# Spreading the FP4 weight decoding over more attention steps, with the sync engine's queue reordered to match and the FFN's transposes spaced out

A Trainium2 kernel in raw Bass, reviewed for correctness before it was run.

## The reference

~~~python
import numpy as np
import jax
import jax.numpy as jnp
def _softmax(x, axis=-1):
    return jax.nn.softmax(x, axis=axis)
def _gelu(x):
    return jax.nn.gelu(x, approximate=True)
def _silu(x):
    return jax.nn.silu(x)
def _sigmoid(x):
    return jax.nn.sigmoid(x)
def _layernorm(x, axis=-1, eps=1e-05):
    m = jnp.mean(x, axis=axis, keepdims=True)
    v = jnp.var(x, axis=axis, keepdims=True)
    return (x - m) / jnp.sqrt(v + eps)
def _scatter_add(tgt, idx, src, axis=0):
    return tgt.at[idx].add(src)
def _segment_sum(src, seg, n):
    return jax.ops.segment_sum(src, seg, n)
kernel_name = 'mk_flamingo_gated_d1_seqx_r4_eae122'
def setup_inputs(seed: int=0):
    np.random.seed(seed)
    _w = jnp.asarray
    def _rec_inputs():
        import jax
        import jax.numpy as jnp
        _rk = jax.random.key(seed)
        x = -0.000125 + 0.9999 * jax.random.normal(jax.random.fold_in(_rk, 1), (16, 100, 512), jnp.float32)
        _lenS = 100 - jax.random.randint(jax.random.fold_in(_rk, 7), (16,), 0, max(1, 100 // 4) + 1, jnp.int32)
        _lenS2 = 361 - jax.random.randint(jax.random.fold_in(_rk, 8), (16,), 0, max(1, 361 // 4) + 1, jnp.int32)
        _ctx_2048P = jax.random.normal(jax.random.fold_in(_rk, 11), (16, 16, 512), jnp.float32)
        _ctx_2048c = jax.random.dirichlet(jax.random.fold_in(_rk, 511), 0.3 * jnp.ones((16,), jnp.float32), (16, 361))
        _ctx_2048t = jnp.einsum('bsk,bkd->bsd', _ctx_2048c, _ctx_2048P)
        _ctx_2048t = _ctx_2048t * jax.lax.rsqrt(jnp.mean(jnp.square(_ctx_2048t)) + 1e-12) * 0.953939
        ctx_2048 = -0.000514642 + 1.00011 * (_ctx_2048t + 0.3 * jax.random.normal(jax.random.fold_in(_rk, 611), (16, 361, 512), jnp.float32))
        _validS = jnp.arange(100)[None, :] < _lenS[:, None]
        _validS2 = jnp.arange(361)[None, :] < _lenS2[:, None]
        _causal = jnp.tril(jnp.ones((100, 100), dtype=bool))
        mask_BxS2_bk0 = jnp.logical_not(jnp.broadcast_to(_validS2[:, :], (16, 361)))
        _g = jax.random.normal(jax.random.fold_in(_rk, 9001), (2, 1), jnp.float32)
        _g = jnp.sign(_g) * jnp.maximum(jnp.abs(_g), 1.0) + (_g == 0) * 1.0
        g_xattn = _g[0]
        g_ffn = _g[1]
        return (x, ctx_2048, mask_BxS2_bk0, g_xattn, g_ffn)
    x, ctx_2048, mask_BxS2_bk0, g_xattn, g_ffn = _rec_inputs()
    def _L0_xattn_setup():
        import jax, jax.numpy as jnp
        import numpy as np
        H = 512
        NH = 16
        HD = H // NH
        EPS = 1e-06
        def rmsnorm(x, w, eps=EPS):
            var = jnp.mean(x * x, axis=-1, keepdims=True)
            return x * jax.lax.rsqrt(var + eps) * w
        key = jax.random.key(seed)
        ks = jax.random.split(key, 9)
        B, L, M = (4, 1024, 64)
        s = 1.0 / np.sqrt(H)
        return {'hidden_states': jax.random.normal(ks[0], (B, L, H), dtype=jnp.float32), 'memory_tokens': jax.random.normal(ks[1], (B, M, H), dtype=jnp.float32), 'memory_mask': jax.random.randint(ks[2], (B, M), 0, 2).astype(bool), 'norm_w': jnp.ones((H,), dtype=jnp.float32), 'wq': jax.random.normal(ks[3], (H, H), dtype=jnp.float32) * s, 'wk': jax.random.normal(ks[4], (H, H), dtype=jnp.float32) * s, 'wv': jax.random.normal(ks[5], (H, H), dtype=jnp.float32) * s, 'wo': jax.random.normal(ks[6], (H, H), dtype=jnp.float32) * s, 'wg': jax.random.normal(ks[7], (H, H), dtype=jnp.float32) * s}
    _L0_xattn_all = _L0_xattn_setup()
    _L0_xattn_in = {k: v for k, v in _L0_xattn_all.items() if k in ('norm_w', 'wq', 'wk', 'wv', 'wo', 'wg')}
    del _L0_xattn_all
    def _L0_ffn_setup():
        import jax, jax.numpy as jnp
        import numpy as np
        _FP4_LUT = jnp.array([0.0, 0.5, 1.0, 1.5, 2.0, 3.0, 4.0, 6.0, -0.0, -0.5, -1.0, -1.5, -2.0, -3.0, -4.0, -6.0], dtype=jnp.float32)
        GROUP_SIZE = 128
        EPS = 1e-06
        def _dequant_fp4(packed_i32, scales_f16, group_size):
            out_f, in_p = packed_i32.shape
            w = packed_i32.astype(jnp.uint32)
            shifts = jnp.arange(8, dtype=jnp.uint32) * 4
            nib = w[:, :, None] >> shifts & jnp.uint32(15)
            vals = _FP4_LUT[nib.astype(jnp.int32)].reshape(out_f, in_p * 8)
            s = scales_f16.astype(jnp.float32).T
            s_full = jnp.repeat(s, group_size, axis=1)
            return vals * s_full
        key = jax.random.key(seed)
        k1, k2, k3, k4, k5 = jax.random.split(key, 5)
        B, S, H, I = (4, 512, 512, 1408)
        x = jax.random.normal(k1, (B, S, H), dtype=jnp.float32)
        gate_up_packed = jax.random.randint(k2, (2 * I, H // 8), 0, 2147483647, dtype=jnp.int32)
        gate_up_scales = jax.random.uniform(k3, (H // GROUP_SIZE, 2 * I), dtype=jnp.float32).astype(jnp.float16)
        down_packed = jax.random.randint(k4, (H, I // 8), 0, 2147483647, dtype=jnp.int32)
        down_scales = jax.random.uniform(k5, (I // GROUP_SIZE, H), dtype=jnp.float32).astype(jnp.float16)
        return {'x': x, 'gate_up_packed': gate_up_packed, 'gate_up_scales': gate_up_scales, 'down_packed': down_packed, 'down_scales': down_scales}
    _L0_ffn_all = _L0_ffn_setup()
    _L0_ffn_in = {k: v for k, v in _L0_ffn_all.items() if k in ('gate_up_packed', 'gate_up_scales', 'down_packed', 'down_scales')}
    del _L0_ffn_all
    return {'x': x, 'ctx_2048': ctx_2048, 'mask_BxS2_bk0': mask_BxS2_bk0, 'g_xattn': g_xattn, 'g_ffn': g_ffn, 'L0_xattn_norm_w': _L0_xattn_in['norm_w'], 'L0_xattn_wq': _L0_xattn_in['wq'], 'L0_xattn_wk': _L0_xattn_in['wk'], 'L0_xattn_wv': _L0_xattn_in['wv'], 'L0_xattn_wo': _L0_xattn_in['wo'], 'L0_xattn_wg': _L0_xattn_in['wg'], 'L0_ffn_gate_up_packed': _L0_ffn_in['gate_up_packed'], 'L0_ffn_gate_up_scales': _L0_ffn_in['gate_up_scales'], 'L0_ffn_down_packed': _L0_ffn_in['down_packed'], 'L0_ffn_down_scales': _L0_ffn_in['down_scales']}
def reference(x, ctx_2048, mask_BxS2_bk0, g_xattn, g_ffn, L0_xattn_norm_w, L0_xattn_wq, L0_xattn_wk, L0_xattn_wv, L0_xattn_wo, L0_xattn_wg, L0_ffn_gate_up_packed, L0_ffn_gate_up_scales, L0_ffn_down_packed, L0_ffn_down_scales):
    import jax
    import jax.numpy as jnp
    def _L0_xattn_ref(hidden_states, memory_tokens, memory_mask, norm_w, wq, wk, wv, wo, wg):
        import jax, jax.numpy as jnp
        import numpy as np
        H = 512
        NH = 16
        HD = H // NH
        EPS = 1e-06
        def rmsnorm(x, w, eps=EPS):
            var = jnp.mean(x * x, axis=-1, keepdims=True)
            return x * jax.lax.rsqrt(var + eps) * w
        B, L, C = hidden_states.shape
        M = memory_tokens.shape[1]
        scale = HD ** (-0.5)
        x = rmsnorm(hidden_states, norm_w)
        q = (x @ wq.T).reshape(B, L, NH, HD)
        k = (memory_tokens @ wk.T).reshape(B, M, NH, HD)
        v = (memory_tokens @ wv.T).reshape(B, M, NH, HD)
        attn = jnp.einsum('blhd,bmhd->bhlm', q, k) * scale
        attn = jnp.where(memory_mask[:, None, None, :], attn, -jnp.inf)
        attn = jax.nn.softmax(attn, axis=-1)
        attn = jnp.nan_to_num(attn, nan=0.0)
        out = jnp.einsum('bhlm,bmhd->blhd', attn, v).reshape(B, L, C)
        out = out @ wo.T
        gate = jax.nn.sigmoid(x @ wg.T)
        return gate * out
    def _L0_ffn_ref(x, gate_up_packed, gate_up_scales, down_packed, down_scales):
        import jax, jax.numpy as jnp
        import numpy as np
        _FP4_LUT = jnp.array([0.0, 0.5, 1.0, 1.5, 2.0, 3.0, 4.0, 6.0, -0.0, -0.5, -1.0, -1.5, -2.0, -3.0, -4.0, -6.0], dtype=jnp.float32)
        GROUP_SIZE = 128
        EPS = 1e-06
        def _dequant_fp4(packed_i32, scales_f16, group_size):
            out_f, in_p = packed_i32.shape
            w = packed_i32.astype(jnp.uint32)
            shifts = jnp.arange(8, dtype=jnp.uint32) * 4
            nib = w[:, :, None] >> shifts & jnp.uint32(15)
            vals = _FP4_LUT[nib.astype(jnp.int32)].reshape(out_f, in_p * 8)
            s = scales_f16.astype(jnp.float32).T
            s_full = jnp.repeat(s, group_size, axis=1)
            return vals * s_full
        I = gate_up_packed.shape[0] // 2
        w_gu = _dequant_fp4(gate_up_packed, gate_up_scales, GROUP_SIZE)
        w_down = _dequant_fp4(down_packed, down_scales, GROUP_SIZE)
        gate_up = jnp.einsum('bsh,oh->bso', x, w_gu)
        gate, up = (gate_up[..., :I], gate_up[..., I:])
        h = jax.nn.silu(gate) * up
        y = jnp.einsum('bsi,hi->bsh', h, w_down)
        rms = jnp.sqrt(jnp.mean(y * y, axis=-1, keepdims=True) + EPS)
        return y / rms
    x = x + jnp.tanh(g_xattn[0]) * _L0_xattn_ref(_layernorm(x, axis=-1), ctx_2048, mask_BxS2_bk0, L0_xattn_norm_w, L0_xattn_wq, L0_xattn_wk, L0_xattn_wv, L0_xattn_wo, L0_xattn_wg)
    x = x + jnp.tanh(g_ffn[0]) * _L0_ffn_ref(_layernorm(x, axis=-1), L0_ffn_gate_up_packed, L0_ffn_gate_up_scales, L0_ffn_down_packed, L0_ffn_down_scales)
    return x
_drawn_inputs = setup_inputs
def setup_inputs(seed=0):
    import zlib
    import numpy as np
    out = dict(_drawn_inputs(seed))
    spreads = {'L0_xattn_norm_w': (1.0, 0.2)}
    factors = {}
    for name, (base, spread) in spreads.items():
        noise = np.random.default_rng([zlib.crc32(name.encode()), seed]).standard_normal(out[name].shape)
        drawn = base * np.exp(spread * noise) if base else spread * noise
        out[name] = jnp.asarray(drawn.astype(out[name].dtype))
    for name, factor in factors.items():
        out[name] = (out[name] * factor).astype(out[name].dtype)
    return out
~~~

## The kernel before

This version passed the check below.

Parts that the change does not touch are left out, as marked.

~~~python
from contextlib import ExitStack
import numpy as np
import concourse.bass as bass
from concourse import mybir
F32, F32R, BF16, F16 = mybir.dt.float32, mybir.dt.float32r, mybir.dt.bfloat16, mybir.dt.float16
I32, I16, U8 = mybir.dt.int32, mybir.dt.int16, mybir.dt.uint8
ALU = mybir.AluOpType
ACT = mybir.ActivationFunctionType
AXIS_X = mybir.AxisListType.X
B, L, D = 16, 100, 512
M = 361
HEADS, HD = 16, 32
KT = D // 128
NB = 4
GROUPS = B // NB
GT = NB * L
HG = 4
HPG = HEADS // HG
TAIL = 96
KC = NB * TAIL
CHUNK = 128
CHUNKS = KC // CHUNK
STEPS = HEADS
SEGMENTS = (((0, 96, 0), (96, 32, 1)), ((0, 64, 0), (64, 64, 1)), ((0, 32, 0), (32, 32, 1), (64, 64, 1)))
VW = HD + 2
HALF = D // 2
VALUES_SET = 2 + sum(len(rows) for rows in SEGMENTS)
FF = 1408
FT = FF // 128
TOKENS = B * L
TG = 320
FGROUPS = TOKENS // TG
ROWS = (128, 128, 64)
OTILES = tuple(min(128, TOKENS - n) for n in range(0, TOKENS, 128))
RING = 2 * TG
TILES_BESIDE = [[n for n, rows in enumerate(OTILES) if TG * (j - 1) < 128 * n + rows <= TG * j] for j in range(FGROUPS + 1)]
FP4_UNIT = 16384.0
MASKED = 1e30
KINDS = "uduudu"
PIECES = len(KINDS) * (GROUPS - 1)
UP_PIECES, DOWN_PIECES = KINDS.count("u") * (GROUPS - 1), KINDS.count("d") * (GROUPS - 1)
LEFT = [sum(1 if k == "u" else 2 for k in KINDS[:q]) for q in range(len(KINDS) + 1)]
LN_EPS, RMS_EPS = 1e-5, 1e-6
def build(nc, x, ctx_tail, ctx_full, mask, mask_tail, g_xattn, g_ffn, norm_w, wq, wk, wv, wo, wg,
          packed, gu_scales, dn_scales, identity, shifts, x1_dram, gu_dram, dn_dram, out):
    es = ExitStack()
    with es:
        def sem(name):
            return es.enter_context(nc.semaphore(name))
        def sb(stack, name, shape, dt):
            return stack.enter_context(nc.sbuf_tensor(name, shape, dt))
# ... lines 52 to 122 left out
        bank = [es.enter_context(nc.psum_tensor(f"bank{i}", [128, 512], F32)) for i in range(8)]
        PJ, SC, PT, PV = bank[0:2], bank[2:6], bank[6], bank[7]
        FLAGS = bank[7]
# ... lines 126 to 150 left out
        s_pv, s_inv, s_on = sem("attn_ready"), sem("inverse_ready"), sem("attn_normed")
        s_gate, s_gated, s_x1 = sem("gate_ready"), sem("gated_ready"), sem("x1_ready")
        f_load, f_ctxhi, f_ctx, f_bias = sem("full_loaded"), sem("full_ctx_hi"), sem("full_ctx_split"), sem("full_bias")
        f_ln, f_pow, f_xn = sem("full_ln_chain"), sem("full_rstd"), sem("full_xn_ready")
# ... lines 155 to 164 left out
        s_scale, s_scaleb, s_shifted = sem("scale_cut"), sem("scale_last_bit"), sem("codes_shifted")
        s_dec, s_left, s_kept = sem("piece_decoded"), sem("piece_left"), [sem(f"piece_kept{s}") for s in range(2)]
        s_unit = sem("gate_up_scales_cast")
        s_wgu, s_wdn = [sem(f"gate_up_weight{t}") for t in range(FT)], sem("down_weights")
# ... lines 169 to 171 left out
        s_mt, s_mthi, s_mtlo = sem("mT_ready"), sem("mT_hi"), sem("mT_lo")
        s_gu, s_ea, s_ed = sem("gate_up_ready"), sem("group_scaled_act"), sem("group_scaled_dve")
        s_gate_sum, s_up_sum = sem("gate_summed"), sem("up_summed")
        s_tg, s_sg, s_h, s_hhi, s_hlo = (sem(n) for n in ("tanh_gate", "silu_gate", "hidden_ready", "hidden_hi", "hidden_lo"))
        s_dn, s_sq, s_ms, s_rr, s_cy, s_yo = (sem(n) for n in ("down_chunk", "y_squared", "mean_square", "rrms_ready", "coef_ready", "out_ready"))
        s_out = [sem(f"out_stored{s}") for s in range(2)]
        block = es.enter_context(nc.Block())
        HI, LO = 0, 1
        def wait_apart(engine, semaphore, value):
            engine.wait_ge(semaphore, value)
            engine.sem_inc(s_apart, 1)
        ROUND, TURNED = (2, 3, 4, 5, 0), bank[1]
        TURN_AT = (5, 6, 7)
        def product_bank(j, t, i, k):
            return bank[ROUND[(2 * KT * (FT * j + t) + KT * i + k) % len(ROUND)]]
        def ring(first, count):
            return slice(first % RING, first % RING + count)
        def chunks_beside(j, t):
            chunks = [(n, c) for n in TILES_BESIDE[j] for c in range(FT)]
            per = len(TILES_BESIDE[j])
            return chunks[per * t:per * t + per]
        def tiles_done(j, t):
            if t == 0:
                j, t = j - 1, FT
            return [n for n, c in chunks_beside(j, t - 1) if c == FT - 1] if j > 0 else []
        def phase_barrier(engine):
            engine.sem_inc(s_pa, 1)
            engine.wait_ge(s_pa, 5)
        PASSES = ((HI, HI), (HI, LO), (LO, HI))
        def product(out_ap, lhs, rhs, tiles):
            last = None
            for t in range(tiles):
                for p, (a, b) in enumerate(PASSES):
# ... lines 205 to 207 left out
        CYCLE = ["X0", "X1", "X2", "X3", "Q0", "K0", "T2", "A0", "A1", "A2", "Q1", "B0", "K1", "T3", "B1", "O0", "O1", "B2",
                 "Q2", "O2", "O3", "K2", "T0", "G0", "Q3", "K3", "G1", "T1", "G2", "G3"]
        OF_LAST = ("T2", "T3", "O0", "O1", "O2", "O3")
        SPLIT_JOBS = [n for n in CYCLE if n[0] in "XQKABT"]
        HEAD = ["X0", "X1", "X2", "X3", "Q0", "K0", "A0"]
        BESIDE = {0: ["Q1", "B0"], 1: ["K1", "T3", "B1"], 2: ["O0"], 3: ["O1", "B2"], 4: ["Q2", "O2"], 5: ["O3", "K2", "T0"],
                  6: ["G0"], 7: ["Q3"], 8: ["K3", "G1"], 9: ["T1", "G2"], 10: ["G3"], 11: ["X0", "X1"], 12: ["X2", "X3", "Q0"],
                  13: ["K0", "T2"], 14: ["A0"], 15: ["A1", "A2"]}
        LOOP_FROM, NEXT_FROM = 6, 11
        NORM_AT = {6: 0, 7: 1, 8: 2, 9: 3}
        CTX_AT = {9: (0, 1), 10: (2,), 11: (3,)}
        MASK_AT = 11
        AHEAD = 2
        SCORES_AT = 2
        PIECE_AT = {8 + q: q for q in range(len(KINDS))}
        STATS_AT, TURNED_AT = 12, {13: 0, 14: 1, 15: 2}
        FIRST_CYCLE = [n for n in CYCLE if n not in OF_LAST]
        LAST_CYCLE = [n for n in CYCLE if n in OF_LAST]
        SPLIT_OF_LAST = sum(n[0] == "T" for n in OF_LAST)
        def order(c):
            return {0: FIRST_CYCLE, GROUPS: LAST_CYCLE}.get(c, CYCLE) if isinstance(c, int) else CYCLE
        def job_bank(c, name):
            return PJ[order(c).index(name) % 2]
        def split_count(c, name):
            if isinstance(c, int) and c in (0, GROUPS):
                before = len(SPLIT_JOBS) * c - SPLIT_OF_LAST if c else 0
                return before + [n for n in order(c) if n in SPLIT_JOBS].index(name) + 1
            return len(SPLIT_JOBS) * c - SPLIT_OF_LAST + SPLIT_JOBS.index(name) + 1
        def exists(c, name):
            return not isinstance(c, int) or (1 <= c if name in OF_LAST else 0 <= c < GROUPS)
        def before_in_bank(c, name):
            at = order(c).index(name) - 2
            while at < 0:
                c = c - 1
                if isinstance(c, int) and c < 0:
                    return None
                at += len(order(c))
            return c, order(c)[at]
        def beside(g, i):
            jobs = [(g + 1 if i >= NEXT_FROM or n in OF_LAST and i > LOOP_FROM else g, n) for n in BESIDE[i]]
            return [job for job in jobs if exists(*job)]
        def step_ahead(g, i):
            g, i = (g, i + AHEAD) if i + AHEAD < STEPS else (g + 1, i + AHEAD - STEPS)
            return [(g, i)] if not isinstance(g, int) or g < GROUPS else []
        def scores_at(g, i):
            if i % HPG != SCORES_AT:
                return []
            g, hg = (g, i // HPG + 1) if i // HPG + 1 < HG else (g + 1, 0)
            return [(g, hg)] if not isinstance(g, int) or g < GROUPS else []
        def last_step(g, i):
# ... lines 258 to 265 left out
        FULL_JOBS = [f"V{c}" for c in range(CHUNKS)] + ["X"] + [f"{k}{hg}" for hg in range(HG) for k in "KQT"]
        def full_count(b, name):
            return len(FULL_JOBS) * b + FULL_JOBS.index(name) + 1
        SETUP = 8
        FJ, FO = bank[0], bank[1]
        @block.sync
        def _(sp):
            sp.dma_start(gates[:, 0:1], g_xattn.unsqueeze(0).broadcast_to([128, 1])).then_inc(s_gates, 16)
            sp.dma_start(gates[:, 1:2], g_ffn.unsqueeze(0).broadcast_to([128, 1])).then_inc(s_gates, 16)
            for b in range(NB):
                sp.dma_start(xn[:, b, :], x[b]).then_inc(s_x[b], 16)
            sp.dma_start(normw[:, :], norm_w).then_inc(s_normw, 16)
            def load_weight(name, w):
                sp.dma_start(raw[name][:, :, :], w.rearrange("(k p) n -> p k n", p=128)).then_inc(s_w[name], 16)
            def load_tail_mask(g):
                sp.dma_start(mraw[:, :], mask_tail[bass.ds(g, 1), :].broadcast_to([128, KC])).then_inc(s_mraw, 16)
            load_weight("wq", wq)
            sp.dma_start(ident[:, :], identity).then_inc(s_ident, 16)
            sp.dma_start(ctx_raw[:, :, :], ctx_tail[0]).then_inc(s_ctx, 16)
            load_weight("wk", wk)
            sp.dma_start(maskall[:, :], mask).then_inc(s_mask, 16)
            sp.dma_start(mraw[:, :], mask_tail[0:1, :].broadcast_to([128, KC])).then_inc(s_mraw, 16)
            load_weight("wv", wv)
            load_weight("wg", wg)
            load_weight("wo", wo)
            sp.dma_start(shift[:, :], shifts).then_inc(s_shift, 16)
            sp.dma_start(scale16[:, :], gu_scales).then_inc(s_scales, 16)
            def load_residual(g, b):
                sp.dma_start(xa[:, b % 2, :], x[bass.ds(NB * g + b, 1)].rearrange("o t d -> (o t) d")).then_inc(s_xa[b % 2], 16)
            def load_next(g):
                for b in range(NB):
                    sp.wait_ge(s_pj, split_count(g, f"X{b}"))
                    sp.dma_start(xn[:, b, :], x[bass.ds(NB * (g + 1) + b, 1)].rearrange("o t d -> (o t) d")).then_inc(s_x[b], 16)
                wait_apart(sp, s_ctxlo, KT * (g + 1))
                sp.dma_start(ctx_raw[:, :, :], ctx_tail[bass.ds(g + 1, 1)].rearrange("o p k c -> (o p) k c")).then_inc(s_ctx, 16)
                wait_apart(sp, s_mb, g + 1)
                load_tail_mask(g + 1)
            def outputs(g, last):
                for b in range(NB):
                    sp.wait_ge(s_x1, NB * g + b + 1)
                    sp.dma_start(x1_dram[bass.ds(NB * g + b, 1)].rearrange("o t d -> (o t) d"), gate[b][:, :])\
                      .then_inc(s_x1st[b], 16)
                    if b + 2 < NB:
                        load_residual(g, b + 2)
                    elif not last:
                        load_residual(g + 1, b - 2)
            def load_piece(g, q):
                sp.dma_start(words[q % 2][:, :], packed[bass.ds(len(KINDS) * g + q, 1), :, :].broadcast_to([4, 32, D]))\
                  .then_inc(s_words[q % 2], 16)
            def load_scales(g, q):
                d = KINDS[:q].count("d")
                sp.dma_start(scale[:, :], dn_scales[bass.ds(KINDS.count("d") * g + d, 1), :].broadcast_to([128, 2 * D]))\
                  .then_inc(s_dscale, 16)
            def keep_piece(g, q):
                for r in range(LEFT[q + 1] - LEFT[q]):
                    sp.wait_ge(s_left, LEFT[-1] * g + LEFT[q] + r + 1)
                    if KINDS[q] == "u":
                        to = gu_dram[bass.ds(KINDS.count("u") * g + KINDS[:q].count("u"), 1), :, :]
                    else:
                        to = dn_dram[bass.ds(2 * (KINDS.count("d") * g + KINDS[:q].count("d")) + r, 1), :, :]
                    s = (LEFT[q] + r) % 2
                    sp.dma_start(to.rearrange("o p c -> (o p) c"), left[s][:, :].bitcast(F32)).then_inc(s_kept[s], 16)
            def next_piece(g, q):
                if q + 2 < len(KINDS):
                    sp.wait_ge(s_dec, len(KINDS) * g + q + 1)
                    load_piece(g, q + 2)
                keep_piece(g, q)
                if KINDS[q] == "d" and "d" in KINDS[q + 1:]:
                    load_scales(g, KINDS.index("d", q + 1))
            def pieces_before(g):
                load_piece(g, 0)
                load_piece(g, 1)
                load_scales(g, KINDS.index("d"))
            def load_gate_up(tiles):
                for t in tiles:
                    sp.dma_start(wgu[t][:, :, :].rearrange("p k c -> p (k c)").bitcast(F32), gu_dram[t]).then_inc(s_wgu[t], 16)
            def load_down():
                for c in range(FT):
                    for half in range(2):
                        sp.dma_start(wdn[c][half][:, :].bitcast(F32), dn_dram[2 * (c // 2) + half, :, D * (c % 2):D * (c % 2) + D]).then_inc(s_wdn, 16)
            def all_kept():
                for s in range(2):
                    sp.wait_ge(s_kept[s], 16 * (1 + LEFT[-1] // 2 * (GROUPS - 1)))
            x1_flat = x1_dram.rearrange("b t d -> (b t) d")
            out_flat = out.rearrange("b t d -> (b t) d")
            def load_x1(j):
                sp.dma_start(xb[:, 0:2, :], x1_flat[bass.ds(TG * j, 256), :].rearrange("(m p) d -> p m d", p=128)).then_inc(s_xb, 16)
                sp.dma_start(xb[0:64, 2, :], x1_flat[bass.ds(TG * j + 256, 64), :]).then_inc(s_xb, 16)
            def full_loads(b):
                sp.dma_start(ctx_raw[:, :, 0:M], ctx_full[bass.ds(b, 1)].rearrange("o k p c -> p (o k) c")).then_inc(f_load, 16)
                sp.dma_start(xa[:, 0, :], x[bass.ds(b, 1)].rearrange("o t d -> (o t) d")).then_inc(f_load, 16)
                sp.dma_start(mraw[:, 0:M], mask[bass.ds(b, 1), :].broadcast_to([128, M])).then_inc(f_load, 16)
            def full_store(b):
                sp.wait_ge(f_x1, b + 1)
                sp.dma_start(x1_dram[bass.ds(b, 1)].rearrange("o t d -> (o t) d"), xa[:, 0, :]).then_inc(f_st, 16)
                sp.wait_ge(f_st, 16 * (b + 1))
            for s in range(2):
                sp.sem_inc(s_kept[s], 16)
            with sp.If(wants_full(sp)):
                sp.wait_ge(s_pjlo, len(HEAD))
                sp.wait_ge(s_mb, 1)
                full_loads(0)
                with sp.Fori(0, B - 1) as b:
                    full_store(b)
                    full_loads(b + 1)
                full_store(B - 1)
                with sp.Fori(0, GROUPS - 1) as g:
                    pieces_before(g)
                    for q in range(len(KINDS)):
                        next_piece(g, q)
                all_kept()
                phase_barrier(sp)
                load_gate_up(range(FT))
                load_x1(0)
                load_down()
            with sp.Else():
                for b in range(NB):
                    sp.sem_inc(s_x1st[b], 16)
                for b in range(2):
                    load_residual(0, b)
                load_next(0)
                with sp.Fori(0, GROUPS - 2) as g:
                    pieces_before(g)
                    for q in range(4):
                        next_piece(g, q)
                    load_next(g + 1)
                    for q in range(4, len(KINDS)):
                        next_piece(g, q)
                    outputs(g, False)
                pieces_before(GROUPS - 2)
                for q in range(len(KINDS)):
                    next_piece(GROUPS - 2, q)
                outputs(GROUPS - 2, False)
                all_kept()
                sp.wait_ge(s_ctxlo, KT * GROUPS)
                sp.wait_ge(s_pj, split_count(GROUPS - 1, "X3"))
                load_gate_up((5, 6))
                sp.wait_ge(s_pj, split_count(GROUPS - 1, "B2"))
                load_gate_up((0, 1, 2, 3, 4))
                sp.wait_ge(s_pj, split_count(GROUPS - 1, "K3"))
                load_gate_up((7, 8, 9, 10))
                sp.wait_ge(s_g, NB * GROUPS)
                for b in range(NB):
                    sp.wait_ge(s_x1st[b], 32)
                load_x1(0)
                load_down()
                outputs(GROUPS - 1, True)
                for b in range(NB):
                    sp.wait_ge(s_x1st[b], 16 * (GROUPS + 1))
            sp.sem_inc(s_stored, 1)
            def load_residual_tile(n):
                if n >= 2:
                    sp.wait_ge(s_yo, n - 1)
                sp.dma_start(xr[n % 2][0:OTILES[n], :], x1_flat[128 * n:128 * n + OTILES[n], :]).then_inc(s_xr[n % 2], 16)
            def store_tile(n):
                sp.wait_ge(s_yo, n + 1)
                sp.dma_start(out_flat[128 * n:128 * n + OTILES[n], :], yo[n % 2][0:OTILES[n], :]).then_inc(s_out[n % 2], 16)
            def next_x1(j):
                sp.wait_ge(s_mn, 3 * j)
# ... lines 425 to 429 left out
            for j in range(1, FGROUPS + 1):
                for n in TILES_BESIDE[j]:
                    if n == TILES_BESIDE[j][-1] and j + 2 < FGROUPS:
                        next_x1(j + 2)
                    store_tile(n)
                    if n + 2 < len(OTILES):
                        load_residual_tile(n + 2)
            for s in range(2):
                sp.wait_ge(s_out[s], 16 * len(OTILES[s::2]))
        @block.gpsimd
        def _(pool):
            nc.gpsimd.memset(halfpow[:, :], -0.5).then_inc(s_pconst, 1)
            nc.gpsimd.memset(ones[:, :], 1.0).then_inc(s_pconst, 1)
            def mask_bias(g):
                wait_apart(pool, s_mraw, 16 * (g + 1))
                if not isinstance(g, int) or g:
                    wait_apart(pool, s_sc, STEPS * g)
                nc.gpsimd.tensor_scalar(mb[:, :], mraw[:, :], 1.0, MASKED, ALU.subtract, ALU.mult).then_inc(s_mb, 1)
            def ctx_lo(g, k):
# ... lines 449 to 451 left out
            def layer_pow(g, b):
                pool.wait_ge(s_ln, 3 * (NB * g + b) + 3)
                nc.gpsimd.tensor_tensor(rstd[0:L, b:b + 1], var[0:L, b:b + 1], halfpow[0:L, b:b + 1], ALU.pow)\
                  .then_inc(s_pow, 1)
            def step(g, i, last=False):
                if last and i == STATS_AT:
                    ffn_rstd(0)
# ... lines 459 to 544 left out
        def _(act):
# ... lines 546 to 553 left out
            def ctx_hi(g, k):
                if k == 0:
                    act.wait_ge(s_ctx, 16 * (g + 1))
                    if not isinstance(g, int) or g:
                        act.wait_ge(s_pj, split_count(g - 1, "K3"))
                nc.scalar.activation(ctxT[HI][:, k, :], ctx_raw[:, k, :], ACT.Copy).then_inc(s_ctxhi, 1)
            def job_hi(c, name):
                n = int(name[1])
                src = job_bank(c, name)
                if name[0] == "G":
                    act.wait_ge(s_g, NB * c + n + 1)
                    if not isinstance(c, int) or c:
                        act.wait_ge(s_x1st[n], 16 * c + 16)
                    nc.scalar.activation(gate[n][:, :], src[0:L, :], ACT.Tanh, scale=0.5).then_inc(s_gate, 1)
                    return
                act.wait_ge(s_pj, split_count(c, name))
                if name[0] in "AB":
                    for first, count, blk in SEGMENTS[n]:
# ... lines 572 to 593 left out
            def probsT_hi(g, i):
# ... lines 595 to 598 left out
                nc.scalar.activation(pT[i % 2][HI][:, :, :].rearrange("k c t -> k (c t)"), PT[:, 0:CHUNKS * L],
                                     ACT.Copy).then_inc(s_pthi, 1)
            def step(g, i, last=False):
                probsT_hi(g, i)
                for ahead in step_ahead(g, i):
# ... lines 604 to 653 left out
            with act.If(wants_full(act)):
                act.wait_ge(s_vones, 2)
                job_hi(0, "A0")
                act.wait_ge(s_pjlo, len(HEAD))
                with act.Fori(0, B) as b:
                    act.wait_ge(f_load, 48 * b + 48)
# ... lines 660 to 675 left out
                    act.wait_ge(f_g, b + 1)
                    nc.scalar.activation(gate[0][:, :], FJ[0:L, :], ACT.Tanh, scale=0.5).then_inc(f_gate, 1)
                act.wait_ge(f_gate, B)
                phase_barrier(act)
# ... lines 680 to 745 left out
        def _(dve):
# ... lines 747 to 755 left out
            def job_lo(c, name):
                n = int(name[1])
                dve.wait_ge(s_pjhi, split_count(c, name))
                src = job_bank(c, name)
                if name[0] in "AB":
# ... lines 761 to 775 left out
            def layer_stats(g, b):
                c = 3 * (NB * g + b)
                dve.wait_ge(s_x[b], 16 * (g + 1))
                nc.vector.bn_stats(stats[0:L, b, :], xn[:, b, :]).then_inc(s_ln, 1)
                wait_apart(dve, s_ln, c + 1)
                nc.vector.bn_aggr(mv[0:L, b, :], stats[0:L, b, :]).then_inc(s_ln, 1)
# ... lines 782 to 784 left out
            def normalise(g, b):
                dve.wait_ge(s_pow, NB * g + b + 1)
                nc.vector.tensor_scalar(xn[:, b, :], xn[:, b, :], mv[0:L, b, 0:1], rstd[0:L, b:b + 1], ALU.subtract, ALU.mult)\
                  .then_inc(s_xn, 1)
            def row_max(g, i):
                dve.wait_ge(s_sc, STEPS * g + i + 1)
                nc.vector.tensor_reduce(nmax[:, i % 4, :], SC[i % HPG][0:L, 0:KC].rearrange("t (b k) -> t b k", b=NB),
                                        AXIS_X, ALU.max, negate=True).then_inc(s_max, 1)
            def probsT_lo(g, i):
                dve.wait_ge(s_pthi, STEPS * g + i + 1)
                nc.vector.tensor_tensor(pT[i % 2][LO][:, :, :].rearrange("k c t -> k (c t)"), PT[:, 0:CHUNKS * L],
                                        pT[i % 2][HI][:, :, :].rearrange("k c t -> k (c t)").bitcast(F32), ALU.subtract)\
                  .then_inc(s_ptlo, 1)
            def attn_norm(g, i):
                n, hg, h = STEPS * g + i, i // HPG, i % HPG
                pv = PV[0:L, 0:NB * VW].rearrange("t (b w) -> t b w", w=VW)
                dve.wait_ge(s_pv, n + 1)
                nc.vector.reciprocal(rinv[:, i % 4, :].unsqueeze(2), pv[:, :, HD:HD + 1]).then_inc(s_inv, 1)
                dve.wait_ge(s_inv, n + 1)
                nc.vector.tensor_tensor(o[hg % 2][:, :, HD * h:HD * h + HD], pv[:, :, 0:HD],
                                        rinv[:, i % 4, :].unsqueeze(2).broadcast_to([L, NB, HD]), ALU.mult).then_inc(s_on, 1)
            def output(g, b):
                n = NB * g + b
                dve.wait_ge(s_gate, n + 1)
                dve.wait_ge(s_o, n + 1)
                nc.vector.scalar_tensor_tensor(gate[b][:, :], gate[b][:, :], 1.0, job_bank(g + 1, f"O{b}")[0:L, :],
                                               ALU.add, ALU.mult).then_inc(s_gated, 1)
                dve.wait_ge(s_gated, n + 1)
                dve.wait_ge(s_xa[b % 2], 32 * g + 16 * (b // 2 + 1))
                nc.vector.scalar_tensor_tensor(gate[b][:, :], gate[b][:, :], coef_a[0:L, bass.ds(n, 1)], xa[:, b % 2, :],
                                               ALU.mult, ALU.add).then_inc(s_x1, 1)
            def step(g, i, last=False):
                def dequant(stage):
                    if not last and i in PIECE_AT:
                        decode(g, PIECE_AT[i], stage)
                probsT_lo(g, i)
                dequant(0)
                if not isinstance(g, int) or g or i:
                    attn_norm(*last_step(g, i))
                dequant(1)
                for ahead in step_ahead(g, i):
                    row_max(*ahead)
                dequant(2)
                if not last and i in NORM_AT:
                    layer_stats(g + 1, NORM_AT[i])
                if last and i == STATS_AT:
                    for m in range(3):
                        ffn_stats(0, m)
                dequant(3)
                for c, name in beside(g, i):
                    if name[0] == "O":
                        output(c - 1, int(name[1]))
                    elif name[0] != "G":
                        job_lo(c, name)
                if not last and i - 1 in NORM_AT:
                    normalise(g + 1, NORM_AT[i - 1])
                dequant(4)
                if last and i == STATS_AT:
                    ffn_normalise(0, 0)
                elif last and i == STATS_AT + 1:
                    for m in (1, 2):
                        ffn_normalise(0, m)
                if last and i in TURNED_AT:
                    mT_lo(0, TURNED_AT[i])
            for b in range(NB):
                layer_stats(0, b)
            for b in range(NB):
                normalise(0, b)
            for k in range(KT):
# ... lines 854 to 865 left out
            for f in range(2):
                nc.vector.tensor_scalar(flagdiag[:, f, :], ident[0:B, 0:B], flags[:, f:f + 1], None, ALU.mult).then_inc(s_setup, 1)
            job_lo(0, "K0")
            dve.wait_ge(s_flags, 1)
# ... lines 870 to 876 left out
            SIGN, MAGNITUDE = 0x80008000 - (1 << 32), 0x0E000E00
            def decode(g, q, stage):
                n, d = len(KINDS) * g + q, KINDS.count("d") * g + KINDS[:q].count("d")
                word, code = words[q % 2], fp4[:, :]
                down = KINDS[q] == "d"
                if stage == 0:
                    dve.wait_ge(s_words[q % 2], 16 * (len(KINDS) // 2 * g + q // 2 + 1))
                    nc.vector.tensor_scalar(word[:, :], word[:, :], shift[:, 0:1], None, ALU.logical_shift_left).then_inc(s_shifted, 1)
                    if down:
                        dve.wait_ge(s_dscale, 16 * (d + 1))
# ... lines 887 to 898 left out
                elif stage == 3:
                    dve.wait_ge(s_dec, n + 1)
                    m = LEFT[q]
                    dve.wait_ge(s_kept[m % 2], 16 * (LEFT[-1] // 2 * g + m // 2 + 1))
                    if down:
                        nc.vector.tensor_tensor(left[m % 2][:, :], code.bitcast(F16), scale_a[:, :], ALU.mult).then_inc(s_left, 1)
                    else:
                        nc.vector.tensor_copy(left[m % 2][:, :], code.bitcast(F16)).then_inc(s_left, 1)
                elif down:
                    m = LEFT[q] + 1
                    dve.wait_ge(s_scaleb, d + 1)
                    dve.wait_ge(s_kept[m % 2], 16 * (LEFT[-1] // 2 * g + m // 2 + 1))
                    nc.vector.tensor_tensor(left[m % 2][:, :], code.bitcast(F16), scale[:, :], ALU.mult).then_inc(s_left, 1)
            def scales_cast():
                dve.wait_ge(s_shift, 16)
# ... lines 914 to 916 left out
            def ffn_stats(j, m):
# ... lines 918 to 928 left out
                dve.wait_ge(s_bln, 3 * j + 2)
                nc.vector.tensor_scalar(var[:, 0:3], mv[:, 0:3, 1], LN_EPS, None, ALU.add).then_inc(s_bln, 1)
            def ffn_normalise(j, m):
                rows = ROWS[m]
# ... lines 933 to 963 left out
            with dve.If(wants_full(dve)):
                job_lo(0, "A0")
                dve.wait_ge(s_pjlo, len(HEAD))
                dve.wait_ge(s_vones, VALUES_SET)
                dve.wait_ge(s_mb, 1)
# ... lines 969 to 974 left out
                with dve.Fori(0, B) as b:
# ... lines 976 to 993 left out
                    for hg in range(HG):
                        full_lo(b, f"K{hg}")
                        full_lo(b, f"Q{hg}")
                        for h in range(HPG):
                            n = HEADS * b + HPG * hg + h
                            dve.wait_ge(f_sc, n + 1)
                            nc.vector.tensor_reduce(nmax[:, h, 0:1], SC[h][0:L, 0:KC], AXIS_X, ALU.max, negate=True).then_inc(f_max, 1)
                            dve.wait_ge(f_pthi, n + 1)
                            nc.vector.tensor_tensor(pT[0][LO][:, :, :].rearrange("k c t -> k (c t)"), PT[:, 0:CHUNKS * L],
# ... lines 1003 to 1011 left out
                    dve.wait_ge(f_o, b + 1)
                    nc.vector.scalar_tensor_tensor(gate[1][:, :], gate[0][:, :], 1.0, FO[0:L, :], ALU.add, ALU.mult)\
                      .then_inc(f_gated, 1)
                    dve.wait_ge(f_gated, b + 1)
                    nc.vector.scalar_tensor_tensor(xa[:, 0, :], gate[1][:, :], coef_a[0:L, bass.ds(b, 1)], xa[:, 0, :],
                                                   ALU.mult, ALU.add).then_inc(f_x1, 1)
                scales_cast()
                with dve.Fori(0, GROUPS - 1) as g:
                    for q in range(len(KINDS)):
                        for stage in range(5):
                            decode(g, q, stage)
                phase_barrier(dve)
                dve.sem_inc(s_gated, NB * GROUPS)
# ... lines 1025 to 1029 left out
                    mT_lo(0, m)
            with dve.Else():
                job_lo(0, "A0")
                for i in range(AHEAD):
                    row_max(0, i)
                job_lo(0, "A1")
                job_lo(0, "A2")
                for i in range(LOOP_FROM):
                    step(0, i)
                scales_cast()
                with dve.Fori(0, GROUPS - 1) as g:
                    for i in range(LOOP_FROM, STEPS):
                        step(g, i)
                    for i in range(LOOP_FROM):
                        step(g + 1, i)
                for i in range(LOOP_FROM, STEPS):
                    step(GROUPS - 1, i, True)
                attn_norm(GROUPS - 1, STEPS - 1)
                job_lo(GROUPS, "T3")
                for b in range(NB):
                    output(GROUPS - 1, b)
            def scale_add(j, t, i, k):
                n = FT * j + t
                onto = part[n % 2][i][k - 2][:, :]
                dve.wait_ge(s_gu, 2 * KT * n + KT * i + k + 1)
                dve.wait_ge(s_ea, 4 * n + 2 * i + k - 1)
                nc.vector.scalar_tensor_tensor(onto, product_bank(j, t, i, k)[:, 0:TG], scale32[:, t, i, k:k + 1], onto,
# ... lines 1057 to 1114 left out
        def _(pe):
            def open_bank(c, name):
# ... lines 1117 to 1120 left out
                if other[0] == "G":
                    pe.wait_ge(s_gate, NB * c + int(other[1]) + 1)
                elif other[0] == "O":
                    pe.wait_ge(s_gated, NB * (c - 1) + int(other[1]) + 1)
                else:
                    pe.wait_ge(s_pjlo, split_count(c, other))
            def job(c, name):
                n = int(name[1])
# ... lines 1129 to 1143 left out
                elif name[0] == "Q":
                    if n == 0:
                        pe.wait_ge(s_pjlo, split_count(c, "X3"))
                    last = product(dst[:, 0:GT], lambda a, k: W["wq"][a][:, k, 128 * n:128 * n + 128],
                                   lambda a, k: xT[a][:, k, :], KT)
                elif name[0] == "T":
                    owner = c - 1 if name in OF_LAST else c
                    pe.wait_ge(s_on, STEPS * owner + HPG * n + HPG)
                    for b in range(NB):
                        last = nc.tensor.transpose(dst[:, L * b:L * b + L], o[n % 2][:, b, :], ident[0:L, 0:L])
# ... lines 1154 to 1157 left out
                else:
                    pe.wait_ge(s_pjlo, split_count(c, "T3"))
                    last = product(dst[0:L, :], lambda a, k: oT[a][:, k, L * n:L * n + L], lambda a, k: W["wo"][a][:, k, :], KT)
                    last.then_inc(s_o, 1)
                    return
                last.then_inc(s_pj, 1)
            def scores(g, hg):
                n = STEPS * g + HPG * hg
                pe.wait_ge(s_pjlo, split_count(g, max(f"K{hg}", f"Q{hg}", key=CYCLE.index)))
                if hg == 0:
                    pe.wait_ge(s_mb, g + 1)
# ... lines 1169 to 1190 left out
            def attend(g, i):
                n = STEPS * g + i
                pe.wait_ge(s_ptlo, n + 1)
                if i in (0, STEPS // 2):
                    pe.wait_ge(s_pjlo, split_count(g, "B2" if i else "A2"))
                if not isinstance(n, int) or n:
                    pe.wait_ge(s_on, n)
# ... lines 1198 to 1201 left out
                last.then_inc(s_pv, 1)
            def step(g, i, last=False):
                transpose_probs(g, i)
                if not isinstance(g, int) or g or i:
# ... lines 1206 to 1269 left out
            with pe.If(wants_full(pe)):
                for name in ("wg", "wo"):
                    pe.wait_ge(s_split[name], KT)
                pe.wait_ge(s_pjlo, len(HEAD))
                with pe.Fori(0, B) as b:
                    for name in FULL_JOBS[0:CHUNKS + 1]:
# ... lines 1276 to 1368 left out
INPUTS = ("x", "ctx_tail", "ctx_full", "mask", "mask_tail", "g_xattn", "g_ffn", "norm_w", "wq", "wk", "wv", "wo", "wg",
# ... lines 1370 to 1403 left out
def kernel(**inputs):
# ... lines 1405 to 1409 left out
    for name in INPUTS:
        a = np.ascontiguousarray(laid[name])
        arrays[f"in_{name}"] = a
        args.append(nc.dram_tensor(f"in_{name}", a.shape, mybir.dt.from_np(a.dtype), kind="ExternalInput").ap())
    args.append(nc.dram_tensor("x1_scratch", (B, L, D), F32, kind="Internal").ap())
    args.append(nc.dram_tensor("gate_up_scratch", (UP_PIECES, 128, 2 * D), F32, kind="Internal").ap())
    args.append(nc.dram_tensor("down_scratch", (2 * DOWN_PIECES, 128, 2 * D), F32, kind="Internal").ap())
    args.append(nc.dram_tensor("out_x", (B, L, D), F32, kind="ExternalOutput").ap())
# ... lines 1418 to 1421 left out
~~~

## The change

The decoding of the packed FFN weights is cut into its 26 stages and issued two per step over steps 6 to 15 and 0 to 2, instead of one whole piece per step over steps 8 to 13. The sync engine's per-trip program is rewritten to follow the same schedule. Piece loads, piece stores, token loads and the x1 stores are now queued at the step where the data they wait for is produced, and the context load at step 13, after the steps that produce what it waits for. The FFN's transposes for the next token group move from tiles 5, 6, 7 to tiles 5, 7, 9 so that they do not crowd consecutive tiles.

~~~diff
--- before.py
+++ after.py
@@ -180,9 +180,9 @@
         def wait_apart(engine, semaphore, value):
             engine.wait_ge(semaphore, value)
             engine.sem_inc(s_apart, 1)
         ROUND, TURNED = (2, 3, 4, 5, 0), bank[1]
-        TURN_AT = (5, 6, 7)
+        TURN_AT = (5, 7, 9)
         def product_bank(j, t, i, k):
             return bank[ROUND[(2 * KT * (FT * j + t) + KT * i + k) % len(ROUND)]]
         def ring(first, count):
             return slice(first % RING, first % RING + count)
@@ -218,9 +218,11 @@
         CTX_AT = {9: (0, 1), 10: (2,), 11: (3,)}
         MASK_AT = 11
         AHEAD = 2
         SCORES_AT = 2
-        PIECE_AT = {8 + q: q for q in range(len(KINDS))}
+        STAGES = [(q, stage) for q in range(len(KINDS)) for stage in range(5 if KINDS[q] == "d" else 4)]
+        DECODE_AT = {((LOOP_FROM + n // 2) % STEPS, 1): STAGES[n:n + 2] for n in range(0, len(STAGES), 2)}
+        CONTEXT_AT = 13
         STATS_AT, TURNED_AT = 12, {13: 0, 14: 1, 15: 2}
         FIRST_CYCLE = [n for n in CYCLE if n not in OF_LAST]
         LAST_CYCLE = [n for n in CYCLE if n in OF_LAST]
         SPLIT_OF_LAST = sum(n[0] == "T" for n in OF_LAST)
@@ -291,47 +293,50 @@
             sp.dma_start(shift[:, :], shifts).then_inc(s_shift, 16)
             sp.dma_start(scale16[:, :], gu_scales).then_inc(s_scales, 16)
             def load_residual(g, b):
                 sp.dma_start(xa[:, b % 2, :], x[bass.ds(NB * g + b, 1)].rearrange("o t d -> (o t) d")).then_inc(s_xa[b % 2], 16)
-            def load_next(g):
-                for b in range(NB):
-                    sp.wait_ge(s_pj, split_count(g, f"X{b}"))
-                    sp.dma_start(xn[:, b, :], x[bass.ds(NB * (g + 1) + b, 1)].rearrange("o t d -> (o t) d")).then_inc(s_x[b], 16)
+            def load_tokens(g, b):
+                sp.wait_ge(s_pj, split_count(g, f"X{b}"))
+                sp.dma_start(xn[:, b, :], x[bass.ds(NB * (g + 1) + b, 1)].rearrange("o t d -> (o t) d")).then_inc(s_x[b], 16)
+            def load_context(g):
                 wait_apart(sp, s_ctxlo, KT * (g + 1))
                 sp.dma_start(ctx_raw[:, :, :], ctx_tail[bass.ds(g + 1, 1)].rearrange("o p k c -> (o p) k c")).then_inc(s_ctx, 16)
                 wait_apart(sp, s_mb, g + 1)
                 load_tail_mask(g + 1)
-            def outputs(g, last):
+            def load_next(g):
                 for b in range(NB):
-                    sp.wait_ge(s_x1, NB * g + b + 1)
-                    sp.dma_start(x1_dram[bass.ds(NB * g + b, 1)].rearrange("o t d -> (o t) d"), gate[b][:, :])\
-                      .then_inc(s_x1st[b], 16)
-                    if b + 2 < NB:
-                        load_residual(g, b + 2)
-                    elif not last:
-                        load_residual(g + 1, b - 2)
+                    load_tokens(g, b)
+                load_context(g)
+            def output(g, b, last=False):
+                sp.wait_ge(s_x1, NB * g + b + 1)
+                sp.dma_start(x1_dram[bass.ds(NB * g + b, 1)].rearrange("o t d -> (o t) d"), gate[b][:, :])\
+                  .then_inc(s_x1st[b], 16)
+                if b + 2 < NB:
+                    load_residual(g, b + 2)
+                elif not last:
+                    load_residual(g + 1, b - 2)
             def load_piece(g, q):
                 sp.dma_start(words[q % 2][:, :], packed[bass.ds(len(KINDS) * g + q, 1), :, :].broadcast_to([4, 32, D]))\
                   .then_inc(s_words[q % 2], 16)
             def load_scales(g, q):
                 d = KINDS[:q].count("d")
                 sp.dma_start(scale[:, :], dn_scales[bass.ds(KINDS.count("d") * g + d, 1), :].broadcast_to([128, 2 * D]))\
                   .then_inc(s_dscale, 16)
-            def keep_piece(g, q):
-                for r in range(LEFT[q + 1] - LEFT[q]):
-                    sp.wait_ge(s_left, LEFT[-1] * g + LEFT[q] + r + 1)
-                    if KINDS[q] == "u":
-                        to = gu_dram[bass.ds(KINDS.count("u") * g + KINDS[:q].count("u"), 1), :, :]
-                    else:
-                        to = dn_dram[bass.ds(2 * (KINDS.count("d") * g + KINDS[:q].count("d")) + r, 1), :, :]
-                    s = (LEFT[q] + r) % 2
-                    sp.dma_start(to.rearrange("o p c -> (o p) c"), left[s][:, :].bitcast(F32)).then_inc(s_kept[s], 16)
-            def next_piece(g, q):
-                if q + 2 < len(KINDS):
+            def keep(g, q, r):
+                sp.wait_ge(s_left, LEFT[-1] * g + LEFT[q] + r + 1)
+                if KINDS[q] == "u":
+                    to = gu_dram[bass.ds(KINDS.count("u") * g + KINDS[:q].count("u"), 1), :, :]
+                else:
+                    to = dn_dram[bass.ds(2 * (KINDS.count("d") * g + KINDS[:q].count("d")) + r, 1), :, :]
+                s = (LEFT[q] + r) % 2
+                sp.dma_start(to.rearrange("o p c -> (o p) c"), left[s][:, :].bitcast(F32)).then_inc(s_kept[s], 16)
+            def behind_decoding(g, q, stage):
+                if stage == 2 and q + 2 < len(KINDS):
                     sp.wait_ge(s_dec, len(KINDS) * g + q + 1)
                     load_piece(g, q + 2)
-                keep_piece(g, q)
-                if KINDS[q] == "d" and "d" in KINDS[q + 1:]:
+                elif stage > 2:
+                    keep(g, q, stage - 3)
+                if stage == 4 and "d" in KINDS[q + 1:]:
                     load_scales(g, KINDS.index("d", q + 1))
             def pieces_before(g):
                 load_piece(g, 0)
                 load_piece(g, 1)
@@ -358,8 +363,22 @@
             def full_store(b):
                 sp.wait_ge(f_x1, b + 1)
                 sp.dma_start(x1_dram[bass.ds(b, 1)].rearrange("o t d -> (o t) d"), xa[:, 0, :]).then_inc(f_st, 16)
                 sp.wait_ge(f_st, 16 * (b + 1))
+            def cycle(g, last=False):
+                pieces_before(g)
+                for i in range(LOOP_FROM, LOOP_FROM + STEPS):
+                    i %= STEPS
+                    for place in range(3):
+                        for unit in DECODE_AT.get((i, place), ()):
+                            behind_decoding(g, *unit)
+                    for name in BESIDE[i]:
+                        if name[0] == "X" and not last:
+                            load_tokens(g + 1, int(name[1]))
+                        elif name[0] == "O":
+                            output(g, int(name[1]))
+                    if i == CONTEXT_AT and not last:
+                        load_context(g + 1)
             for s in range(2):
                 sp.sem_inc(s_kept[s], 16)
             with sp.If(wants_full(sp)):
                 sp.wait_ge(s_pjlo, len(HEAD))
@@ -370,10 +389,10 @@
                     full_loads(b + 1)
                 full_store(B - 1)
                 with sp.Fori(0, GROUPS - 1) as g:
                     pieces_before(g)
-                    for q in range(len(KINDS)):
-                        next_piece(g, q)
+                    for unit in STAGES:
+                        behind_decoding(g, *unit)
                 all_kept()
                 phase_barrier(sp)
                 load_gate_up(range(FT))
                 load_x1(0)
@@ -384,19 +403,10 @@
                 for b in range(2):
                     load_residual(0, b)
                 load_next(0)
                 with sp.Fori(0, GROUPS - 2) as g:
-                    pieces_before(g)
-                    for q in range(4):
-                        next_piece(g, q)
-                    load_next(g + 1)
-                    for q in range(4, len(KINDS)):
-                        next_piece(g, q)
-                    outputs(g, False)
-                pieces_before(GROUPS - 2)
-                for q in range(len(KINDS)):
-                    next_piece(GROUPS - 2, q)
-                outputs(GROUPS - 2, False)
+                    cycle(g)
+                cycle(GROUPS - 2, True)
                 all_kept()
                 sp.wait_ge(s_ctxlo, KT * GROUPS)
                 sp.wait_ge(s_pj, split_count(GROUPS - 1, "X3"))
                 load_gate_up((5, 6))
@@ -408,9 +418,10 @@
                 for b in range(NB):
                     sp.wait_ge(s_x1st[b], 32)
                 load_x1(0)
                 load_down()
-                outputs(GROUPS - 1, True)
+                for b in range(NB):
+                    output(GROUPS - 1, b, True)
                 for b in range(NB):
                     sp.wait_ge(s_x1st[b], 16 * (GROUPS + 1))
             sp.sem_inc(s_stored, 1)
             def load_residual_tile(n):
@@ -812,34 +823,33 @@
                 dve.wait_ge(s_gated, n + 1)
                 dve.wait_ge(s_xa[b % 2], 32 * g + 16 * (b // 2 + 1))
                 nc.vector.scalar_tensor_tensor(gate[b][:, :], gate[b][:, :], coef_a[0:L, bass.ds(n, 1)], xa[:, b % 2, :],
                                                ALU.mult, ALU.add).then_inc(s_x1, 1)
-            def step(g, i, last=False):
-                def dequant(stage):
-                    if not last and i in PIECE_AT:
-                        decode(g, PIECE_AT[i], stage)
+            def step(g, i, last=False, cycle=None):
+                def dequant(place):
+                    if cycle is not None:
+                        for q, stage in DECODE_AT.get((i, place), ()):
+                            decode(cycle, q, stage)
                 probsT_lo(g, i)
                 dequant(0)
                 if not isinstance(g, int) or g or i:
                     attn_norm(*last_step(g, i))
-                dequant(1)
                 for ahead in step_ahead(g, i):
                     row_max(*ahead)
-                dequant(2)
+                dequant(1)
                 if not last and i in NORM_AT:
                     layer_stats(g + 1, NORM_AT[i])
                 if last and i == STATS_AT:
                     for m in range(3):
                         ffn_stats(0, m)
-                dequant(3)
                 for c, name in beside(g, i):
                     if name[0] == "O":
                         output(c - 1, int(name[1]))
                     elif name[0] != "G":
                         job_lo(c, name)
                 if not last and i - 1 in NORM_AT:
                     normalise(g + 1, NORM_AT[i - 1])
-                dequant(4)
+                dequant(2)
                 if last and i == STATS_AT:
                     ffn_normalise(0, 0)
                 elif last and i == STATS_AT + 1:
                     for m in (1, 2):
@@ -1038,11 +1048,11 @@
                     step(0, i)
                 scales_cast()
                 with dve.Fori(0, GROUPS - 1) as g:
                     for i in range(LOOP_FROM, STEPS):
-                        step(g, i)
+                        step(g, i, cycle=g)
                     for i in range(LOOP_FROM):
-                        step(g + 1, i)
+                        step(g + 1, i, cycle=g)
                 for i in range(LOOP_FROM, STEPS):
                     step(GROUPS - 1, i, True)
                 attn_norm(GROUPS - 1, STEPS - 1)
                 job_lo(GROUPS, "T3")
~~~

## The check

The check is the build for the chip, then a run in the instruction-level simulator with its race detector on. The run must end, and the outputs must be finite and agree with the reference within bounds. The ways it can end:

A. it passes
B. a data race: two accesses to the same memory (SBUF, PSUM or DRAM) that nothing orders, a PSUM bank conflict among them
C. a semaphore race: a wait that different increments can meet, or an increment or clear that is not ordered with a wait and can change what the wait sees
D. deadlock or hang: instructions wait on each other for ever, whether the build finds the cycle, the simulator stops, or the run times out
E. NaN or inf turns up in an output or on the way
F. wrong values: finite, but they differ from the reference by more than the check allows
G. a read of memory that was never written or still holds another tile's data, or an access out of bounds
H. the build refuses the kernel: no space, an operand or instruction that the hardware rules do not allow, or a check of the builder such as low-precision accumulation
I. the chip stops the program with an error

## The review, before the run

**Stage table.** `KINDS = "uduudu"` gives 4·4 + 2·5 = 26 stages, so `DECODE_AT` has 13 keys: steps 6..15, 0, 1, 2, all at place 1. Each key falls once in a loop trip. Steps 0 to 5 are traced as `step(g + 1, i, cycle=g)`, so decode indices stay with trip `g`. Steps before the loop and steps 6 to 15 of the last group get `cycle=None`. The "u" pieces lose only stage 4, which was empty for them.

**`words`.** Pieces 0 and 1 load at the start of a trip. Pieces 2 to 5 load after `s_dec` reaches 6g+1..6g+4, at SP steps 7, 9, 11, 13. DVE needs them at steps 10, 12, 14, 1, so each is queued first. Across trips, `words[0]` was last used by piece 4 and `words[1]` by piece 5. `keep(g,4,*)` and `keep(g,5,0)` wait on `s_left` before the next `pieces_before`.

**`left` and `s_kept`.** `LEFT = [0,1,3,4,5,7,8]`. The write of item m waits for 16·(4g + m//2 + 1). That is the initial 16 plus every earlier store from that slot. SP issues the stores at steps 7, 9, 10, 12, 14, 0, 0, 2. DVE writes items 2..7 at steps 10, 12, 14, 0, 0, 2, and each needs the store of m−2 from an earlier SP step. Item 6 at step 0 needs item 4, stored at SP step 14. `all_kept` asks for 16·13 = 208, which matches.

**`fp4`, `scale`, `scale_a`.** The stages stay strictly sequential on DVE, and stage 1 waits on `s_shifted` for its own piece's stage 0, which comes after the previous piece's reads of `fp4`, so the single `fp4` buffer is not overwritten early. `load_scales(g, 4)` follows `keep(g,1,1)`, hence follows stage 4's read of `scale`. Piece 4's stage 0 runs at step 14, after that load was queued at SP step 10. The full branch already ran the stages back to back, so pairing them introduces no new arrangement.

**SP order against the other engines (deadlock).**
- SP step 11 waits for X0 and X1 of group g+1, and step 12 for X2 and X3. Those transposes run at the same steps. Until then DVE needs only loads and stores that SP issued by step 10.
- SP step 13 queues piece 5 before `load_context`. The context waits are `s_ctxlo` 4(g+2), met by splits at steps 9 to 11, and `s_mb` g+2, met by the mask at step 11. That mask needs `s_sc` 16(g+1), complete after the scores at step 10. Item 4's store at SP step 14 comes after this wait but before DVE needs the slot again at step 0.
- SP steps 2 to 5 wait on `s_x1` after piece 5's store, and DVE also decodes before `output`. `load_residual(g,2)` is queued at step 2, and O2 needs it at step 4.
- ACT's G0 at step 6 needs `s_x1st[0]`, stored at SP step 2 of the previous trip.

**Group indices.** `load_tokens(g+1, b)` loads group g+2 after X of g+1, as the old `load_next(g+1)` did. The loop runs g = 0, 1, and `cycle(GROUPS-2, True)` skips the token and context loads. Residual loads still cover group 3.

**Same-semaphore DMAs in flight.** `s_words`, `s_kept`, `s_xa`, `s_x`, `s_dscale` and `s_mraw` each have one transfer outstanding per semaphore. Each reissue sits behind a consumer that already waited. The Trainium skill's DMA page warns about two transfers sharing one semaphore, and that does not arise for these six.

**Tail.** The `load_gate_up` calls still follow the group 2 outputs and `all_kept`, so reuse of attention memory is guarded as before.

**`TURN_AT`, the least trusted place.** Its users are among the left-out lines. FT is 11, so 9 is a legal tile, and a follow-up one tile later lands on 10. `TURNED` is bank 1, outside `ROUND`, so no product bank is shared. In the loop over the output tiles, the SP wait `s_mn` in `next_x1` stands just ahead of the last tile's store, which completes at tile 10 or later. A follow-up two tiles later would hang. No visible line suggests one.

**Numerics.** Arithmetic, operands and dtypes are untouched.

Chances: A 83%, B 4%, C 1%, D 7%, E 1%, F 2%, G 1%, H 1%, I 0%.

Forecast: A

## The result

The version passed the check. It also gave the right result on a Trainium2 chip.

## Why

The change moves instructions in time. Every semaphore threshold in the printed code is the same formula as before. What the printed lines let a reader check is the order on the sync engine (SP) against the order on the vector engine (DVE), and the mapping of stages to trips.

**Every stage runs once per trip.** `KINDS = "uduudu"` gives 4·4 + 2·5 = 26 stages, two per step, so 13 keys: steps 6 to 15, then 0, 1, 2. The modulo in `DECODE_AT` is harmless because 13 is below `STEPS` = 16. One stage per step would need 26 keys, and the later ones would overwrite earlier ones in the dictionary (not run).

**The trip index is carried across the wrap.** Steps 0 to 5 run as `step(g + 1, i, cycle=g)`. With `g + 1` passed to `decode`, piece 4's stage 3 at step 0 would wait for `s_dec` to reach 6(g+1)+5 when only 6g+5 pieces are decoded. DVE would hang on its own later work (not run).

**The `left` slots.** Items 0 to 7 are written by DVE, and stored by SP, at steps 7, 9, 10, 12, 14, 0, 0, 2. Item m waits for `16 * (LEFT[-1] // 2 * g + m // 2 + 1)`: the initial 16 plus every earlier store from that slot. Each such store is queued by SP at an earlier step. After three trips the count is 16·13 = 208 per slot, which is what `all_kept` asks for.

**SP's waits are met before DVE needs what lies behind them.**
- Token loads at SP steps 11 and 12 wait for X0 to X3, placed by `BESIDE` at those steps.
- `load_context` sits at step 13. Its waits are fed by the context splits of `CTX_AT` (steps 9 to 11) and by the mask at `MASK_AT = 11`. The store of item 4 comes behind it at SP step 14. DVE first needs that store for item 6 at step 0.
- The x1 stores start at SP step 2. In DVE code order at step 2, piece 5's stage 3 comes before `output`. That stage needs item 5 stored, which SP queued at step 0, ahead of its own wait on `s_x1`.

That last order matters. If SP waited for `s_x1` before storing item 5, DVE would stop at piece 5's stage 3. The `output` that raises `s_x1` lies later in DVE's code, so each would wait for the other (not run).

**`words` and `scale`.** Piece q + 2 is loaded after `sp.wait_ge(s_dec, len(KINDS) * g + q + 1)`, at SP steps 7, 9, 11, 13. DVE uses those pieces at steps 10, 12, 14, 1. The second scale load follows the store of item 2, hence follows stage 4's read of `scale`. The loads of the next trip follow `keep` of pieces 4 and 5.

**x1 and residuals.** `output(g, 0)` at SP step 2 queues the residual for b = 2 after `s_x1` shows that `xa[0]` was consumed. DVE needs it at step 4. ACT's G0 at step 6 of the next trip waits for `16 * c + 16`, met by the initial 16 and the stores of groups 0 to c−1.

**Not settled.** The users of `TURN_AT` are left out. The printed lines show that 9 is below `FT` = 11 and that `TURNED` is bank 1, outside `ROUND`. The pass shows that (5, 7, 9) is accepted, not which line makes it so. It is also not shown which side of `wants_full` the runs took.

## On a chip

A simulator run executes one interleaving, while on a chip the DMAs finish at times of their own; the Trainium skill's DMA page says that only the full count of a completion semaphore means that the data has landed. The visible waits on the transfers that the change moves use full counts with one transfer per semaphore in flight, and the chip run was right. Whether the new spacing is faster is not shown.

## The review in hindsight

The forecast was right. The deciding step was to place the SP queue and the DVE program side by side, step by step: "SP issues the stores at steps 7, 9, 10, 12, 14, 0, 0, 2. DVE writes items 2..7 at steps 10, 12, 14, 0, 0, 2, and each needs the store of m−2 from an earlier SP step." With the placement of the context load at step 13 and the x1 stores at steps 2 to 5, that closes the hang between SP and DVE as far as the printed lines show, the failure to which the review gave the most weight.

One argument is weaker than it reads: "The full branch already ran the stages back to back, so pairing them introduces no new arrangement." The code does list them so, but nothing printed shows that a checked run entered that branch. The visible `s_dec`, `s_scaleb` and `s_kept` waits are the better ground. The review rightly left `TURN_AT` as the place it could not close, since its users are left out.

## What to carry to other kernels

When work is respread over the steps of a software pipeline, write the step of every producer and consumer for each slot, then check that an in-order queue never waits for something that lies behind work it still has to serve. Where a schedule wraps past the end of a loop body, check that the trip index stays with the trip that started the work. Where steps are dictionary keys taken modulo the loop length, count them. Check also that each DMA semaphore still has one transfer in flight, or that its wait asks for the total of all those in flight, because a partial count does not say which bytes have landed.
